# A change to a kernel

A Trainium2 kernel in raw Bass. Each change is traced through the code before it is run; then its result is given, and at the end why.

## The inputs

From the reference program:

~~~python
kernel_name = 'mk_decoder_preln_d2_seqx_r8_7ea5e7'
~~~

The reference program's inputs, by name, type and shape:

~~~text
x: float32 [32, 128, 128]
ctx_1024: float32 [32, 128, 128]
mask_1x1xSxS2_fk0: float32 [1, 1, 128, 128]
L0_attn_w_qkv: float32 [384, 128]
L0_attn_w_out: float32 [128, 128]
L0_xattn_Wo: float32 [128, 128]
L0_ffn_gate_kernel: float32 [128, 16]
L0_ffn_gate_bias: float32 [16]
L0_ffn_w_gate: float32 [16, 128, 64]
L0_ffn_w_up: float32 [16, 128, 64]
L0_ffn_w_down: float32 [16, 64, 128]
L0_ffn_sw_gate: float32 [128, 128]
L0_ffn_sw_up: float32 [128, 128]
L0_ffn_sw_down: float32 [128, 128]
L1_attn_Wq: float32 [128, 128]
L1_attn_Wk: float32 [128, 128]
L1_attn_Wv: float32 [128, 128]
L1_attn_Wo: float32 [128, 128]
L1_xattn_Wq: float32 [128, 128]
L1_xattn_Wk: float32 [128, 128]
L1_xattn_Wv: float32 [128, 128]
L1_xattn_Wo: float32 [128, 128]
L1_xattn_bo: float32 [128]
L1_ffn_gate: float32 [128, 8]
L1_ffn_experts_w1: float32 [8, 128, 512]
L1_ffn_experts_w2: float32 [8, 512, 128]
L1_ffn_experts_w3: float32 [8, 128, 512]
~~~

## The kernel

This version passes the check below. Parts that the changes do not touch are left out, as marked.

~~~python
from contextlib import ExitStack
import numpy as np
import concourse.bass as bass
from concourse import mybir
F32 = mybir.dt.float32
BF16 = mybir.dt.bfloat16
I32 = mybir.dt.int32
ALU = mybir.AluOpType
ACT = mybir.ActivationFunctionType
AX = mybir.AxisListType
B, S, D = 32, 128, 128
H, HD = 16, 8
# ... lines 13 to 15 left out
UH = 8
UE = {0: UH, 1: UH, 4: 6}
UN = GB * H // UH
# ... lines 19 to 52 left out
PER_GROUP = {
# ... lines 54 to 80 left out
    "s":      (UN, UN, 0, UN, UN, 0, 0),
    "sm":     (0, 0, 0, 0, UN, 0, 0),
    "negm":   (UN, UN, 0, 0, UN, 0, 0),
    "t":      (UN, UN, 0, UN, UN, 0, 0),
    "eb":     (0, 0, 0, 0, UN, 0, 0),
    "e":      (UN, UN, 0, 0, UN, 0, 0),
    "pt":     (UN, UN, 0, 0, UN, 0, 0),
    "pte":    (UN, UN, 0, 0, UN, 0, 0),
    "pv":     (UN, UN, 0, UN, UN, 0, 0),
# ... lines 90 to 121 left out
def decoder(nc, x, ctx, mask, w_qkv, w_out, x0_wo, gate1, bias1, w_gate1, w_up1, w_down1, s_gate1,
            s_up1, s_down1, l_wq, l_wk, l_wv, l_wo, m_wq, m_wk, m_wv, m_wo, m_bo, gate2, e_w1, e_w2,
            e_w3, ident, causal, tri, sel1, before_t, starts, steps, dests, padding, out):
    with ExitStack() as stack:
# ... lines 126 to 158 left out
        s_s = semaphore("s")
        s_sm = semaphore("sm")
        s_negm = semaphore("negm")
        s_t = semaphore("t")
# ... lines 163 to 166 left out
        s_pv = semaphore("pv")
# ... lines 168 to 171 left out
        s_on = semaphore("on")
# ... lines 173 to 213 left out
        def at(name, st, g, k):
            rate = PER_GROUP[name]
            value = STARTS.get(name, 0) + NG * sum(rate[:st]) + rate[st] * g + k
            return max(value, 0) if isinstance(value, int) else value
# ... lines 218 to 252 left out
        work = sb("work", [128, 9 * UW])
# ... lines 254 to 490 left out
        def _(pool):
# ... lines 492 to 502 left out
            def values(st, g, p):
                pool.wait_ge(s_ctx, at("ctx", st, g, 16))
                pool.wait_ge(s_pv, at("pv", st, g - 1, 0))
# ... lines 506 to 544 left out
            for st in range(ADD):
# ... lines 546 to 550 left out
                def body(g, p, first, last):
# ... lines 552 to 557 left out
                    if st == MASKX:
                        for t in range(UN):
# ... lines 560 to 574 left out
        def _(act):
# ... lines 576 to 634 left out
            def copy_out(st, g, b):
                act.wait_ge(s_pv, at("pv", st, g, 2 * b + 2))
                act.activation(OT[:, b % 2, :], back[:, :], ACT.Copy).then_inc(s_ot, 1)
            def slot(st, g, p, t, first, last, flush):
                if st != LINEAR:
                    if t >= 2:
                        if not flush:
                            copy_turned(st, g, t - 2)
                    elif not first:
                        copy_turned(st, g - 1, t + UN - 2)
                if t % 2 == 0:
                    if t >= 4 and not flush:
                        copy_out(st, g, (t - 4) // 2)
                    elif t < 4 and not first:
                        copy_out(st, g - 1, (t + UN - 4) // 2)
                if st == MASKX and not flush:
                    shifted_exponential(st, g, t)
                if st != LINEAR and not flush:
                    exponential(st, g, t)
                if not last and not flush:
# ... lines 655 to 659 left out
            def attention(st):
                for k in range(6):
                    front_part(st, 0, 0, k)
                def body(g, p, first, last):
                    for t in range(UN):
# ... lines 665 to 735 left out
        def _(pe):
# ... lines 737 to 775 left out
                    pe.matmul(front[:, :], w, xT[:, p, :], start=True, stop=True).then_inc(s_q, 1)
                if k == 3 and st != CROSS:
                    if st == LINEAR:
                        pe.wait_ge(s_phi, at("phi", st, g, 2))
                    else:
                        pe.wait_ge(s_qr, at("qr", st, g, 1))
                    w = {SELF: wT[:, WK, :], LINEAR: wT[:, LK, :], MASKX: wm[:, MK, :]}[st]
                    pe.matmul(front[:, :], w, (xT if own else cT)[:, p, :], start=True, stop=True).then_inc(s_k, 1)
                if k == 5 and st != CROSS:
                    if st == LINEAR:
                        pe.wait_ge(s_phi, at("phi", st, g, 4))
                    else:
                        pe.wait_ge(s_kr, at("kr", st, g, 1))
                    if tail:
                        pe.wait_ge(s_oTe, at("oTe", st, g - 2, 1))
                    w = {SELF: wT[:, WV, :], LINEAR: wT[:, LV, :], MASKX: wm[:, MV, :]}[st]
                    for b in range(GB):
                        m = pe.matmul(front[:, b * D:(b + 1) * D], (xT if own else cT)[:, p, b * S:(b + 1) * S], w, start=True, stop=True)
                    m.then_inc(s_v, 1)
            def scores(st, g, p, t):
                if t == 0:
                    pe.wait_ge(s_spread, at("spread", st, g, 64))
                if st == MASKX:
                    pe.wait_ge(s_sm, at("sm", st, g, t - 1))
                else:
                    pe.wait_ge(s_t, at("t", st, g, t - 1))
                b, u = t // 2, t % 2
                cols = slice(b * S, (b + 1) * S)
                for q in range(UH // 2):
                    a = UH // 2 * u + q
                    m = pe.matmul(score[:, t % 2, q * 2 * S:(q + 1) * 2 * S], stacked[:, p, a, cols], spread[:, p, a, :, cols], start=True, stop=True)
                m.then_inc(s_s, 1)
            def turn(st, g, t):
                if st == MASKX:
                    pe.wait_ge(s_eb, at("eb", st, g, t + 1))
                pe.wait_ge(s_e, at("e", st, g, t + 1))
                pe.wait_ge(s_pte, at("pte", st, g, t))
                for h in range(UH):
                    m = pe.transpose(turned[:, h * S:(h + 1) * S], T[:, t % 4, h * S:(h + 1) * S], idf[:, :])
                m.then_inc(s_pt, 1)
            def weigh(st, g, p, t):
                b, u = t // 2, t % 2
                if st == LINEAR:
                    pe.wait_ge(s_t, at("t", st, g, t + 1))
                else:
                    pe.wait_ge(s_pte, at("pte", st, g, t + 1))
                if t == 0:
                    pe.wait_ge(s_ve, at("ve", st, g, 1))
                if u == 0:
                    pe.wait_ge(s_on, at("on", st, g, b))
                for i in range(UH):
                    h = UH * u + i
                    j, s = h % 4, h // 4
                    mov = T[:, t % 4, i * S:(i + 1) * S] if st == LINEAR else PT[:, t % 2, i * S:(i + 1) * S]
                    m = pe.matmul(back[32 * j:32 * j + HD + 1, s * S:(s + 1) * S], V[:, p, b, h, :], mov, start=True, stop=True)
                m.then_inc(s_pv, 1)
            def token_rows(st, g, b):
                pe.wait_ge(s_ot, at("ot", st, g, b + 1))
                for s in range(4):
                    m = pe.transpose(back[:, s * 128:(s + 1) * 128], OT[:, b % 2, s * S:(s + 1) * S], idf[:, :])
                m.then_inc(s_oq, 1)
            def out_rows(st, g, p, others):
                pe.wait_ge(s_on, at("on", st, g, GB))
                if others:
                    if st == CROSS:
                        pe.wait_ge(s_qr, at("qr", st, g + 2, 1))
                    elif st == LINEAR:
                        pe.wait_ge(s_phi, at("phi", st, g + 2, 4))
                    else:
                        pe.wait_ge(s_kr, at("kr", st, g + 2, 1))
                pe.wait_ge(s_xupd, at("xupd", st, g, 0))
                for b in range(GB):
                    m = pe.transpose(front[:, b * S:(b + 1) * S], O[:, p, b, :], idf[:, :])
                m.then_inc(s_oT, 1)
            def project(st, g, p, others):
                pe.wait_ge(s_oTe, at("oTe", st, g, 1))
                if others and st != CROSS:
                    pe.wait_ge(s_ve, at("ve", st, g + 2, 1))
                w = {SELF: wT[:, WOUT, :], CROSS: wT[:, XWO, :], LINEAR: wT[:, LO, :], MASKX: wm[:, MO, :]}[st]
                for b in range(GB):
# ... lines 856 to 863 stand in the diff
                    elif t < 5 and not first:
                        token_rows(st, g - 1, (t + UN - 5) // 2)
                if st != LINEAR:
                    if t >= 2:
                        if not flush:
                            turn(st, g, t - 2)
                    elif not first:
                        turn(st, g - 1, t + UN - 2)
                if not last and not flush:
                    for k in PARTS_AT[st].get(t, ()):
                        front_part(st, g + 1, 1 - p, k, not first)
                if t == 4 and not first:
                    out_rows(st, g - 1, 1 - p, not last)
                if t == 6 and not first:
                    project(st, g - 1, 1 - p, not last)
                if t >= 3:
                    if not flush:
                        weigh(st, g, p, t - 3)
                elif not first:
                    weigh(st, g - 1, 1 - p, t + UN - 3)
            def attention(st):
                if st > 0:
                    pe.wait_ge(s_xupd, at("xupd", st, 0, 0))
                if st == MASKX:
# ... lines 888 to 893 stand in the diff
                groups(pe, body)
                for t in range(7):
                    slot(st, NG, NG % 2, t, False, True, True)
            def experts(st):
                n = CHUNKS[st]
                def routing(g, p, k):
                    if k == 0:
                        pe.wait_ge(s_combTe, at("combTe", st, g, 0))
                        transposed_x(st, g, p)
                    if k == 1:
                        pe.wait_ge(s_xTe, at("xTe", st, g, 1))
                        for b in range(GB):
                            m = pe.matmul(front[:, b * NE[st]:(b + 1) * NE[st]], xT[:, p, b * S:(b + 1) * S], gw[st][:, :], start=True, stop=True)
                        m.then_inc(s_lg, 1)
                    if k == 2:
                        pe.wait_ge(s_comb, at("comb", st, g, 1))
                        for b in range(GB):
                            m = pe.transpose(front[:, :].bitcast(BF16)[:, b * S:(b + 1) * S], combp[:, b, :], idb[:, :])
                        m.then_inc(s_combT, 1)
                def chunk(g, p, c):
                    pg, pc = before(st, g, c)
                    cols = slice(c * 128, (c + 1) * 128)
                    pe.wait_ge(s_silu, at("silu", st, pg, pc + 1))
                    pe.matmul(score[:, 0, (c % 2) * GT:(c % 2 + 1) * GT], wg1[:, cols], xT[:, p, :], start=True, stop=True).then_inc(s_gate, 1)
                    pe.wait_ge(s_gu, at("gu", st, pg, pc + 1))
                    pe.matmul(score[:, 1, (c % 2) * GT:(c % 2 + 1) * GT], wu1[:, cols], xT[:, p, :], start=True, stop=True).then_inc(s_up, 1)
                    if c < C1:
                        if c == 0:
                            pe.wait_ge(s_combTe, at("combTe", st, g, 1))
                        pe.wait_ge(s_h, at("h", st, g, c - 1))
                        pe.matmul(turned[:, (c % 2) * GT:(c % 2 + 1) * GT], sel[:, c, :], combT[:, p, :], start=True, stop=True).then_inc(s_cw, 1)
                def down(g, c):
                    if c == C1:
                        pe.wait_ge(s_gu, at("gu", st, g, c + 1))
                        rows = gu
                    else:
                        pe.wait_ge(s_h, at("h", st, g, c + 1))
                        rows = hid
                    if c == 0:
                        pe.wait_ge(s_xupd, at("xupd", st, g, 0))
                    for b in range(GB):
                        m = pe.matmul(back[:, b * D:(b + 1) * D], rows[:, c % 2, b * S:(b + 1) * S], wd1[:, c, :],
                                      start=(c == 0 and b == 0), stop=(c == n - 1), skip_group_check=True)
                    m.then_inc(s_down, 1)
                pe.wait_ge(s_w1, 16 * W1_LOADS)
                pe.wait_ge(s_tab, 16 * 3)
                pe.wait_ge(s_xupd, at("xupd", st, 0, 0))
                for k in range(3):
                    routing(0, 0, k)
                ROUTE_AT = {1: 0, 3: 1, n - 1: 2}
                def body(g, p, first, last):
                    for c in range(n):
                        if c in ROUTE_AT and not last:
                            routing(g + 1, 1 - p, ROUTE_AT[c])
                        if c == 0 and not first:
                            down(g - 1, n - 1)
                        chunk(g, p, c)
                        if c >= 1:
                            down(g, c - 1)
                groups(pe, body)
                down(NG - 1, n - 1)
            def route():
                st = ROUTE
                def logits(g, p):
                    pe.wait_ge(s_xTe, at("xTe", st, g, 1))
                    for b in range(GB):
                        m = pe.matmul(back[:, b * E2:(b + 1) * E2], xT[:, p, b * S:(b + 1) * S], gw[st][:, :], start=True, stop=True)
                    m.then_inc(s_lg, 1)
                def places(g, p):
                    pe.wait_ge(s_chosen, at("chosen", st, g, 1))
                    ch = chosen[:, p, :].rearrange("p (b e) -> p b e", b=GB)
                    for b in range(GB + 1):
                        if b < GB:
                            m = pe.matmul(score[:, 0, b * E2:(b + 1) * E2], earlier[:, 0, :], ch[:, b, :], start=True, stop=(b == 0))
                        for a in range(b):
                            m = pe.matmul(score[:, 0, b * E2:(b + 1) * E2], earlier[:, 1, :], ch[:, a, :], start=(b == GB and a == 0), stop=(a == b - 1))
                    m.then_inc(s_place, 1)
                pe.wait_ge(s_xupd, at("xupd", st, 0, 0))
                transposed_x(st, 0, 0)
                def body(g, p, first, last):
# ... lines 974 to 1006 left out
                    col = column(t)
                    pe.wait_ge(s_rTe, t + 1)
                    if not isinstance(t, int) or t >= 2:
                        pe.wait_ge(s_tsilu, t - 1)
                    pe.matmul(score[:, 0, p * M2:(p + 1) * M2], xT[:, p, 0:S], wg2[:, bass.ds(col, M2)], start=True, stop=True).then_inc(s_tg, 1)
                    if not first:
                        turn_hidden(t - 1, 1 - p)
                    if not last:
                        turn_rows(t + 1, (q + 1) % QT)
                    if not isinstance(t, int) or t >= 2:
                        pe.wait_ge(s_thid, t - 1)
                    pe.matmul(score[:, 1, p * M2:(p + 1) * M2], xT[:, p, 0:S], wu2[:, bass.ds(col, M2)], start=True, stop=True).then_inc(s_tu, 1)
                    if not first:
                        down(t - 1, 1 - p, column(t - 1))
                tiles(pe, body)
                turn_hidden(TILES - 1, (TILES - 1) % 2)
                down(TILES - 1, (TILES - 1) % 2, column(TILES - 1))
            attention(SELF)
            attention(CROSS)
            experts(MOE)
            attention(LINEAR)
            attention(MASKX)
            route()
            routed_experts()
        @block.vector
        def _(dve):
            dve.memset(heavy[:, 0:2 * WE], 0.0).then_inc(s_zero, 1)
            dve.memset(back[:, :], 0.0).then_inc(s_zero, 1)
            dve.wait_ge(s_x0, 16)
            dve.sem_inc(s_xupd, 1)
            def rows(g):
                return X[:, bass.ds(g * GB, GB), :]
            def statistics(st, g, p):
                if st > SELF:
                    dve.wait_ge(s_xupd, at("xupd", st - 1, g, 1))
                xg = rows(g)
                dve.wait_ge(s_aggr, at("aggr", st, g, 0))
                for b in range(GB):
                    dve.bn_stats(stats[:, b, :], xg[:, b, :]).then_inc(s_stat, 1)
                dve.wait_ge(s_stat, at("stat", st, g, GB))
                settle(dve, "dve")
                for b in range(GB):
                    dve.bn_aggr(mv[:, p, b, :], stats[:, b, :]).then_inc(s_aggr, 1)
                dve.wait_ge(s_aggr, at("aggr", st, g, GB))
                dve.wait_ge(s_rstd, at("rstd", st, g, 0))
                dve.tensor_scalar(veps[:, :], mv[:, p, :, 1], LN_EPS, None, ALU.add).then_inc(s_veps, 1)
            def normalise(st, g, p):
                dve.wait_ge(s_rstd, at("rstd", st, g, 1))
                xg = rows(g)
                for b in range(GB):
                    dve.tensor_scalar(xn[:, p, b, :], xg[:, b, :], mv[:, p, b, 0:1], rstd[:, p, b:b + 1], ALU.subtract, ALU.mult).then_inc(s_xn, 1)
            def query_rest(st, g, rows):
                dve.wait_ge(s_qp, at("qp", st, g, 0))
                dve.wait_ge(s_qe, at("qe", st, g, 1))
                dve.tensor_tensor(rest[:, QRY, :], rows, parts[:, QRY, 0, :], ALU.subtract).then_inc(s_qr, 1)
            def key_rest(st, g, rows):
                dve.wait_ge(s_kp, at("kp", st, g, 0))
                dve.wait_ge(s_ke, at("ke", st, g, 1))
                dve.tensor_tensor(rest[:, KEY, :], rows, parts[:, KEY, 0, :], ALU.subtract).then_inc(s_kr, 1)
            def front_part(st, g, p, k):
                if k == 0 and st == CROSS:
                    key_rest(st, g, front[:, :])
                if k == 1 and st == CROSS:
                    query_rest(st, g, front[:, :])
                if k == 2 and st in (SELF, MASKX):
                    query_rest(st, g, front[:, :])
                if k == 3 and st in (SELF, MASKX):
                    key_rest(st, g, front[:, :])
                if k == 2 and st == LINEAR:
                    dve.wait_ge(s_phi, at("phi", st, g, 2))
                    dve.scalar_tensor_tensor(src[:, p, :], phi_e[:, :], 1.0, phi_r[:, :], ALU.min, ALU.add).then_inc(s_qf, 1)
                if k == 3 and st == LINEAR:
                    dve.wait_ge(s_phi, at("phi", st, g, 4))
                    dve.scalar_tensor_tensor(dense[:, p, :], phi_e[:, :], 1.0, phi_r[:, :], ALU.min, ALU.add).then_inc(s_kf, 1)
                    query_rest(st, g, src[:, p, :])
                if k == 4 and st == LINEAR:
                    key_rest(st, g, dense[:, p, :])
            def scores(st, g, t, between):
                dve.wait_ge(s_s, at("s", st, g, t + 1))
                sv = score[:, t % 2, :].rearrange("p (h k) -> p h k", h=UH)
                tv = T[:, t % 4, :].rearrange("p (h k) -> p h k", h=UH)
                nm = negm[:, t % 2, :]
                if st == LINEAR:
                    dve.tensor_tensor(tv, sv, cm[:, :].unsqueeze(1).broadcast_to([128, UH, S]), ALU.mult).then_inc(s_t, 1)
                    between()
                elif st == MASKX:
                    dve.scalar_tensor_tensor(tv, sv, SCALE, mneg[:, :].unsqueeze(1).broadcast_to([128, UH, S]), ALU.mult, ALU.add).then_inc(s_sm, 1)
                    between()
                    dve.wait_ge(s_sm, at("sm", st, g, t + 1))
                    dve.wait_ge(s_t, at("t", st, g, t - 1))
                    dve.wait_ge(s_eb, at("eb", st, g, t - 1))
                    dve.tensor_reduce(nm, tv, AX.X, ALU.max, negate=True).then_inc(s_negm, 1)
                else:
                    dve.tensor_reduce(nm, sv, AX.X, ALU.max, negate=True).then_inc(s_negm, 1)
                    between()
                    dve.wait_ge(s_negm, at("negm", st, g, t + 1))
                    dve.tensor_tensor(tv, sv, nm.unsqueeze(2).broadcast_to([128, UH, S]), ALU.add).then_inc(s_t, 1)
            def divide(st, g, p, b):
                dve.wait_ge(s_oq, at("oq", st, g, b + 1))
                ov = back[:, :].rearrange("p (h r) -> p h r", h=H)
                d = ov[:, :, HD]
                if st == LINEAR:
                    dve.tensor_scalar(den[:, :], d, DEN_EPS, None, ALU.add).then_inc(s_den, 1)
                    dve.wait_ge(s_den, at("den", st, g, b + 1))
                    d = den[:, :]
                dve.reciprocal(rden[:, :], d).then_inc(s_rden, 1)
                dve.wait_ge(s_rden, at("rden", st, g, b + 1))
                dve.tensor_tensor(O[:, p, b, :].rearrange("p (h d) -> p h d", d=HD), ov[:, :, 0:HD],
                                  rden[:, :].unsqueeze(2).broadcast_to([128, H, HD]), ALU.mult).then_inc(s_on, 1)
            def residual(st, g):
                xg = rows(g)
                if st == MASKX:
                    dve.tensor_tensor(xg, xg, bo[:, :].unsqueeze(1).broadcast_to([128, GB, D]), ALU.add).then_inc(s_bias, 1)
                    dve.wait_ge(s_bias, at("bias", st, g, 1))
                dve.wait_ge(s_y, at("y", st, g, 1))
                dve.tensor_tensor(xg, front[:, :].rearrange("p (b d) -> p b d", b=GB), xg, ALU.add).then_inc(s_xupd, 1)
            def slot(st, g, p, t, first, last, flush):
                def between():
                    if t == 0 and not flush and not last:
                        normalise(st, g + 1, 1 - p)
                    if t % 2 == 1:
                        if t >= 5 and not flush:
                            divide(st, g, p, (t - 5) // 2)
                        elif t < 5 and not first:
                            divide(st, g - 1, 1 - p, (t + UN - 5) // 2)
                    if t > 0 and not flush and not last:
                        for k in PARTS_AT[st].get(t - 1, ()):
                            front_part(st, g + 1, 1 - p, k)
                if flush:
                    between()
                else:
                    if t == 0 and not last:
                        statistics(st, g + 1, 1 - p)
                    scores(st, g, t, between)
                if t == 6 and not first:
                    residual(st, g - 1)
            def attention(st):
                if st == MASKX:
                    dve.tensor_scalar(mneg[:, :], mneg[:, :], -1.0, 1.0, ALU.mult, ALU.add).then_inc(s_mneg, 1)
                    dve.wait_ge(s_mneg, 1)
                    dve.tensor_scalar(mneg[:, :], mneg[:, :], MASKED, None, ALU.mult).then_inc(s_mneg, 1)
                    dve.wait_ge(s_mneg, 2)
                statistics(st, 0, 0)
                normalise(st, 0, 0)
                for k in range(5):
                    front_part(st, 0, 0, k)
                if st == SELF:
                    dve.wait_ge(s_x1, 16)
                def body(g, p, first, last):
                    for t in range(UN):
                        slot(st, g, p, t, first, last, False)
                groups(dve, body)
                for t in range(7):
                    slot(st, NG, NG % 2, t, False, True, True)
            def ranks(st, g, k, val, m, out_i):
                keep = {4: 2, 16: 4, 8: 2}[m]
                v3 = val.rearrange("p (b e) -> p b e", b=GB)
                def step(g, k, ins):
                    ins.then_inc(s_route, 1)
                    dve.wait_ge(s_route, at("route", st, g, k))
                shape = [128, GB, m, m]
                a = wide[:, 0:GB * m * m]
                bq = wide[:, 1024:1024 + GB * m * m]
                comp = v3.unsqueeze(2).broadcast_to(shape)
                cand = v3.unsqueeze(3).broadcast_to(shape)
                av = a.rearrange("p (b j i) -> p b j i", b=GB, j=m)
# ... lines 1173 to 1423 left out
~~~

## The check

Each version is built for the chip and then run in the instruction-level simulator with its race detector on. The run must end, and the outputs must be finite and agree with the reference within bounds. A version can fail by a data race, a semaphore race, a deadlock, NaN or inf, wrong values, a read of memory that it has not written, or a refusal by the build. The simulator fills memory that was never written with NaN and refuses most reads of bytes that still belong to an earlier tile.

## Change 1, to the kernel above

~~~diff
--- before.py
+++ after.py
@@ -856,8 +856,10 @@
                     m = pe.matmul(front[:, b * D:(b + 1) * D], OdT[:, p, b * S:(b + 1) * S], w, start=True, stop=True)
                 m.then_inc(s_y, 1)
             def slot(st, g, p, t, first, last, flush):
-                if not flush:
-                    scores(st, g, p, t)
+                if not flush and t + 1 < UN:
+                    scores(st, g, p, t + 1)
+                elif not flush and not last:
+                    scores(st, g + 1, 1 - p, 0)
                 if t % 2 == 1:
                     if t >= 5 and not flush:
                         token_rows(st, g, (t - 5) // 2)
@@ -888,6 +890,7 @@
                     pe.wait_ge(s_w1, 16 * W1_LOADS)
                 for k in range(6):
                     front_part(st, 0, 0, k, False)
+                scores(st, 0, 0, 0)
                 def body(g, p, first, last):
                     for t in range(UN):
                         slot(st, g, p, t, first, last, False)
~~~

### Trace

1. The hunks, in order.
 - Hunk 1, `slot` on the PE queue: slot t now issues `scores(st, g, p, t + 1)`, and slot 7 issues `scores(st, g + 1, 1 - p, 0)`. It touches score banks t%2, semaphores s_s, s_t, s_sm and s_spread, and the operands stacked and spread at index p or 1-p.
 - Hunk 2, `attention` on PE: `scores(st, 0, 0, 0)` after the six front parts of group 0.

2. Counts. `front` holds GB*D columns in one 512-column bank, so GB = 4, UN = 4*16/8 = 8 and NG = 32/4 = 8. The prologue gives unit 0, slots 0..6 give units 1..7, and slot 7 gives unit 0 of the next group unless `last`. That is 8 per group, in the old order, so every s_s value keeps its meaning. Flush slots issue none, as before.

3. Can the early scores overwrite a bank still being read? Unit t+1 waits `at("t", st, g, t)`, so units up to t-1 are finished on the vector side; unit t-1 is the previous owner of bank (t+1)%2. MASKX waits on s_sm with the same index, and the sm instruction is the only reader of the bank there. For unit 0 of g+1 the wait is 8(g+1)-1, so unit 6 of g is done, which used bank 0. The bank is free because the wait is indexed by unit, not by slot.

4. Can PE block itself inside a group? In slot t it needs vector unit t-1. That unit's `between()` may need `divide`, hence `token_rows` of PE slot t-1, and front parts from `PARTS_AT[...].get(t - 2)`, hence PE slot t-2. Both were issued earlier on PE. Vector's `residual` of slot 6 needs `project` of PE slot 6, also before slot 7. No cycle up to here.

5. Slot 7 waits `at("spread", st, g + 1, 64)` ahead of `token_rows(g, 1)`. Vector's slot 7 runs `divide(g, p, 1)`, which needs that token_rows, before its front parts from key 6. So a cycle needs a query or key part at key 6. `out_rows` in slot 4 already waits on s_kr of g+1 for SELF and MASKX, so key_rest is finished by then; in CROSS it waits on s_qr. LINEAR's key_rest is at k = 4, and its place in PARTS_AT, as well as the DMA issue code, is left out. Nothing printed shows a cycle.

6. Prologue: `scores(st, 0, 0, 0)` waits on spread for group 0, whose rests the vector queue produces in its own `range(5)` before its slot 0. No dependence on a later PE instruction appears.

7. What did the old position of scores order for others? Vector's `scores` writes `T[:, t % 4, ...]` after only `dve.wait_ge(s_s, at("s", st, g, t + 1))`. Nothing there waits on s_pt or s_pv. So reuse of T after four units leans on scores(t) following the readers of unit t-4 on PE.

8. SELF, CROSS, MASKX: the PE reader is `turn(u)`, in slot u+2. For u = t-4 that is slot t-2; scores(t) now stands in slot t-1, still behind. The Trainium skill's TensorE page says matmuls start and complete in program order, so s_s covers the transpose. The margin shrank but holds.

9. LINEAR: the reader is `weigh`, with `mov = T[:, t % 4, i * S:(i + 1) * S] if st == LINEAR`. weigh(u) stands at the end of slot u+3. Unit t = 4: the reader of T[0] is weigh(0), at the end of slot 3. Before, scores(4) opened slot 4, after weigh(0). Now scores(4) opens slot 3, before weigh(0). Its s_s increment therefore says nothing about weigh(0), while vector unit 4 then writes T[0].

10. Does another vector wait cover it? Unit 3's `between()` may run a divide for the previous group, satisfied by token_rows in PE slot 3, which precedes weigh in the slot. Front-part waits in unit 3 concern PE slot 2 work. In slot 6, `residual` waits on s_y from project, ahead of weigh(3) in that slot, while unit 7 writes T[3]. weigh's own wait on s_t at t+1 is a RAW wait of the older unit and does not hold vector back. The same holds for every t from 4, and across groups: unit 0 of g+1 against weigh(4) in slot 7. The read and the write are unordered.

11. Weighing: counts and score banks hold; a hang through spread cannot be shown. The T overwrite in LINEAR has no closing wait on any schedule, so the race detector should report vector's write of T against weigh's read. Forecast: data race.

Verdict before the run: it fails with a data race (chance of passing: 7 in 100).

### Result

The version failed with a data race.

~~~text
RaceCondition: Single-core race (core 0)
WRITE(work) without proper synchronization with prior op READ(work) which is PE instruction #3726, but this WRITE is only synchronized with PE instructions through #3725.
Prior Instruction I-6504 :  PE Matmult wait:S[s_on]>=64 out=[dt.float32@back_set:[[512, 9], [1, 128]]] in=[dt.float32@work_set:[[9216, 128], [1, 128]], dt.float32@V_set:[[1152, 128], [1, 9]]] start_tensor_calc=True stop_tensor_calc=True tile_size=(128, 32) tile_position=(0, 0) 
Current Instruction I-11299 : DVE TensorTensor wait:S[s_s]>=133 out=[dt.float32@work_set:[[9216, 128], [1, 1024]]] in=[dt.float32@score_set:[[2048, 128], [1, 1024]], dt.float32@cm_set:[[128, 128], [0, 8], [1, 128]]] op=AluOpType.mult  update:S[s_t]++1
~~~

## Trying a fix

Steps 9 and 10 found this. The message's write, `s_s` >= 133, is LINEAR group 0 unit 4 (128 + 5); its read, PE #3726 behind `s_on` >= 64, starts `weigh(0)`. The write needs its own wait for `weigh(t - 4)`: `s_pv` count t - 3.

~~~diff
--- before.py
+++ after.py
@@ -1091,4 +1091,5 @@
                 nm = negm[:, t % 2, :]
                 if st == LINEAR:
+                    dve.wait_ge(s_pv, at("pv", st, g, t - 3))
                     dve.tensor_tensor(tv, sv, cm[:, :].unsqueeze(1).broadcast_to([128, UH, S]), ALU.mult).then_inc(s_t, 1)
                     between()
~~~

`s_pv` rises on the last matmul of each weigh, so count t - 3 covers every read of unit t - 4, across groups too. That weigh ends PE slot t - 1, which the old scores position also made vector await, so the wait itself adds no cycle. Later increments follow the counted ones on PE. The remaining risk is the early spread wait in slot 7 of LINEAR or MASKX, whose part placement is left out; a pass is likely. Chance of passing: 84 in 100.

The patched version passed the check.

The run confirms that `s_pv` closes the race in the simulator and that both hunks end there; the patched version was not run on a chip. It cures the fault. In LINEAR the T write again waits for `weigh` of unit t - 4, so that overlap is given up, while the score matmuls stay early. Moving LINEAR's early `scores` behind `weigh` in the PE slot is another place, not tried.

## Why change 1 failed

A T slot may be rewritten only behind its last reader; the rule comes from the code. In LINEAR that reader is `weigh` itself, and what protected it before the change was PE queue order: `scores(t)` stood behind `weigh(t - 4)`, so `s_s` covered the read. The Trainium skill's TensorE page has matmuls complete in program order. A chip would be exposed too, since its overview calls unsynchronised concurrent access a real hazard.

The trace in hindsight. The forecast of a data race was right. Step 9 decided it, and step 10 holds in ruling out the other vector waits.

Step 7 is false in one phrase: "after only" the `s_s` wait. In the SELF and CROSS branch the T write also waits `dve.wait_ge(s_negm, at("negm", st, g, t + 1))`; that wait follows vector's own reduce, so the argument stands.

Step 5 rested on left-out lines (`PARTS_AT` and the spread DMA code). Its doubt about a hang is settled for the simulator, because the patched version keeps both hunks and ends. The same pass supports steps 3 and 8 on the score banks and `turn`.

To carry over. When a producer on an in-order engine is issued earlier, list every access on that engine that its semaphore used to cover and no longer does. Check, stage by stage, whether the next conflicting access to those bytes, here the next write of the buffer, is still ordered behind it.
